# A change to a kernel

A Trainium2 kernel in raw Bass. Each change is traced through the code before it is run; then its result is given, and at the end why.

## The inputs

From the reference program:

~~~python
kernel_name = 'mk_decoder_preln_d1_seqx_r8_5bf762'
~~~

The reference program's inputs, by name, type and shape:

~~~text
x: float32 [32, 128, 128]
ctx_1024: float32 [32, 128, 128]
fside_Bx16xSxS2_0: float32 [32, 16, 128, 128]
fside_SxS2_0: float32 [128, 128]
mask_BxS2_bf0: bool [32, 128]
L0_attn_Wq: float32 [128, 128]
L0_attn_Wk: float32 [128, 128]
L0_attn_Wv: float32 [128, 128]
L0_attn_Wf: float32 [128, 256]
L0_attn_g_norm_w: float32 [32]
L0_attn_Wo: float32 [128, 128]
L0_xattn_Wq: float32 [128, 128]
L0_xattn_bq: float32 [128]
L0_xattn_Wk: float32 [128, 128]
L0_xattn_bk: float32 [128]
L0_xattn_Wv: float32 [128, 128]
L0_xattn_bv: float32 [128]
L0_xattn_Wo: float32 [128, 128]
L0_xattn_bo: float32 [128]
L0_ffn_wi: float32 [512, 128]
L0_ffn_bi: float32 [512]
L0_ffn_wo: float32 [128, 512]
L0_ffn_bo: float32 [128]
L0_ffn_lora_A: float32 [8, 16, 128]
L0_ffn_lora_B: float32 [8, 512, 16]
L0_ffn_gate_w: float32 [8, 128]
L0_ffn_gate_b: float32 [8]
~~~

## The kernel

This version passes the check below. Parts that the changes do not touch are left out, as marked.

~~~python
import concourse.bass as bass
from concourse import mybir
from contextlib import ExitStack
B, T, D = 32, 128, 128
GH, GK, GM = 4, 32, 64
XH, XD = 16, 8
XG = 4
NI = XH // XG
F, E, R = 512, 8, 16
FC = F // 128
PAIRS = B // 2
GROUP = 4
GROUPS = B // GROUP
# ... lines 14 to 16 left out
def need(engine, semaphore, count):
    if isinstance(count, int) and count <= 0:
        return
    engine.wait_ge(semaphore, count)
# ... lines 21 to 25 left out
def named(only):
    return lambda flag, name: flag and (only is None or name in only)
def upto(count, most):
    return min(count, most) if isinstance(count, int) else count
def decoder(nc, x, ctx_in, fside, amask, kmask, g_wq, g_wk, g_wv, g_wf, g_norm, g_wo,
# ... lines 31 to 35 left out
    with stack:
# ... lines 37 to 40 left out
        X = sb("X", [128, B, D])
# ... lines 42 to 75 left out
        kmask_sb = sb("kmask_sb", [128, B * 128], u8)
        la_raw = sb("la_raw", [128, 128])
        gw_raw = sb("gw_raw", [E, 128])
        woT = sb("woT", [128, FC, 128])
        laT = sb("laT", [128, 128])
        gwT = sb("gwT", [128, E])
        bi_col = sb("bi_col", [128, FC])
        neg_bi = sb("neg_bi", [128, FC])
# ... lines 84 to 87 left out
        before = sb("before", [128, E, E])
        P = sb("c_P", [128, 2, XH, 128])
        spare = P[:].rearrange("p q (n c) t -> p (q n) c t", c=FC)
# ... lines 91 to 93 left out
        NT = GROUP * 128
# ... lines 95 to 112 left out
        banks = stack.enter_context(nc.psum_tensor("banks", [128, 8, 512], fp32))
# ... lines 114 to 130 left out
        out_d = out.rearrange("b t d -> t b d")
        X_PARTS = ((0, 2), (2, 4), (4, 8), (8, 16), (16, 24), (24, 32))
        def bank(i):
            return banks[:, i, :]
        def x_part(sp, i):
            lo, hi = X_PARTS[i]
            sp.dma_start(X[:, lo:hi, :], x_d[:, lo:hi, :]).then_inc(s_x[i], 16)
        def setup_sync(sp):
            x_part(sp, 0)
            for src, lo in ((g_wq, 0), (g_wk, 128), (g_wf, 256)):
                sp.dma_start(g_wqkf[:, lo:lo + src.shape[1]], src).then_inc(s_gw, 16)
            sp.dma_start(g_wv_sb[:], g_wv).then_inc(s_gw, 16)
            x_part(sp, 1)
            sp.dma_start(wi_raw, wi.rearrange("(c p) d -> p c d", p=128)).then_inc(s_fw, 16)
            sp.dma_start(lb_in.rearrange("p c k -> p (c k)").rearrange("p (e n) -> p e n", e=E),
                         lora_b.rearrange("e (p c) r -> p e (c r)", c=FC)).then_inc(s_fw, 16)
            sp.dma_start(wo_raw, wo.rearrange("d (c f) -> d c f", c=FC)).then_inc(s_fw, 16)
            sp.dma_start(la_raw[:], lora_a.rearrange("e r d -> (e r) d")).then_inc(s_fw, 16)
            sp.dma_start(gw_raw[:], gate_w).then_inc(s_fw, 16)
            for c in range(FC):
                sp.dma_start(bi_col[:, c:c + 1], bi[c * 128:(c + 1) * 128, None]).then_inc(s_small, 16)
            sp.dma_start(fbo_row[:], bo[None, :]).then_inc(s_small, 16)
            sp.dma_start(gb_sb[:], gate_b[None, :].broadcast_to([128, E])).then_inc(s_small, 16)
            x_part(sp, 2)
            sp.dma_start(g_wo_raw[:], g_wo).then_inc(s_go, 16)
            for h in range(GH):
                sp.dma_start(g_norm_col[GK * h:GK * h + GK, :], g_norm[:, None]).then_inc(s_go, 16)
            for i in range(3, 6):
                x_part(sp, i)
            sp.dma_start(kmask_sb[:], kmask.rearrange("b s -> (b s)")[None, :].broadcast_to([128, B * 128])).then_inc(s_km, 16)
# ... lines 161 to 167 left out
        GW, GO, XW, FW, SMALL = 16 * 4, 16 * 5, 16 * 9, 16 * 5, 16 * (FC + 2)
# ... lines 169 to 201 left out
        def setup_lora(pool):
            pool.wait_ge(s_fw, FW)
            nc.gpsimd.tensor_copy(lb_raw.rearrange("p c (e r) -> p c e r", r=R),
                                  lb_in.rearrange("p c k -> p (c k)").rearrange("p (e c r) -> p c e r", e=E, c=FC)).then_inc(s_lb, 1)
# ... lines 206 to 218 left out
        def setup_tensor_1(pe):
            pe.wait_ge(s_fw, FW)
            turn_weights((bank(7)[:, 128 * c:128 * c + 128], wi_raw[:, c, :], ident[:]) for c in range(FC))
            turn_weights(((bank(3)[:, 0:128], la_raw[:], ident[:]), (bank(3)[:, 128:128 + E], gw_raw[:], ident[0:E, 0:E])))
            turn_weights((bank(5)[:, 128 * c:128 * c + 128], wo_raw[:, c, :], ident[:]) for c in range(FC))
            pe.wait_ge(s_lb, 1)
            places = bank(4).rearrange("k (p c) -> k c p", c=FC)
            turn_weights((places[:, c, :], lb_raw[:, c, :], ident[:]) for c in range(FC))
        def setup_tensor_2(pe):
# ... lines 228 to 233 left out
            for c in range(FC):
                nc.tensor.matmul(bank(6)[:, 128:256], bi_wide[:, c, :], woT[:, c, :], start=(c == 0), stop=False)
            nc.tensor.matmul(bank(6)[:, 128:256], twos[:], fbo_row[:], start=False, stop=True).then_inc(s_wT, 1)
        def setup_vector_0(dve):
# ... lines 238 to 243 left out
            nc.vector.tensor_copy(bi_wide, bi_col[:, :, None].broadcast_to([128, FC, 128])).then_inc(s_dconst, 1)
# ... lines 245 to 251 left out
        def setup_vector_1(dve):
            dve.wait_ge(s_wT, 4)
            nc.vector.tensor_copy(woT[:].rearrange("p i d -> p (i d)"), bank(5)).then_inc(s_wcopy, 1)
# ... lines 255 to 302 left out
        def inner(ap, n):
            return ap[:, :, None].broadcast_to([128, ap.shape[1], n])
        def gsa_tensor(pe, t, par, gate, turn, intra, mix, finish, ahead, only=None):
# ... lines 306 to 328 left out
            def values():
# ... lines 330 to 383 left out
            def outputs():
# ... lines 385 to 402 left out
            on = named(only)
            if on(intra, "attention"):
                attention()
            if on(mix, "turned"):
# ... lines 407 to 411 left out
            if on(intra, "logits"):
                slot_logits()
            if on(gate, "inputs"):
                x_turned()
            if on(mix, "mix"):
                slot_mix()
            if on(gate, "gates"):
                queries_keys_gates()
            if on(turn, "values"):
                values()
            if on(mix, "outputs"):
                outputs()
# ... lines 424 to 427 left out
        def gsa_normalise(act, p):
            need(act, G["neg"], p + 1)
            need(act, G["xTp"], p)
            for b in range(2):
                last = nc.scalar.activation(xn[:, b, :], X[:, 2 * p + b, :] if isinstance(p, int) else
                                            X[:, bass.ds(2 * p + b, 1), :].rearrange("p a d -> p (a d)"),
                                            ACT.Identity, bias=neg_mean[:, b:b + 1], scale=rstd[:, b:b + 1])
            last.then_inc(G["xn"], 1)
        def gsa_scalar(act, t, par, gate, turn, intra, mix, finish, ahead, only=None):
# ... lines 437 to 447 left out
            def logs():
                need(act, G["exp1"], t + 1)
                nc.scalar.activation(wk[:], wk[:], ACT.Ln, bias=1.0).then_inc(G["ln"], 1)
# ... lines 451 to 481 left out
            def outputs():
# ... lines 483 to 486 left out
            def root_logs():
# ... lines 488 to 490 left out
                nc.scalar.activation(rt[:], bank(2)[:, 0:256], ACT.Ln, bias=slot_eps[:, 0:1]).then_inc(G["rt"], 1)
            def roots():
# ... lines 493 to 496 left out
            on = named(only)
            if on(turn, "decays"):
                decays()
            if on(mix, "turned"):
                weights_turned()
            if on(finish, "roots"):
                root_logs()
            if on(turn, "gates"):
                sigmoids()
            if on(finish, "roots"):
                roots()
            if on(gate, "inputs"):
# ... lines 509 to 511 left out
            if on(ahead, "normalise"):
# ... lines 513 to 515 left out
            if on(gate, "gates"):
                absolutes()
            if on(gate, "gates"):
                exps()
            if on(gate, "gates"):
                logs()
            if on(mix, "outputs"):
                outputs()
# ... lines 524 to 533 left out
        def gsa_vector(dve, t, par, gate, turn, intra, mix, finish, ahead, only=None):
# ... lines 535 to 567 left out
            def slot_maxima():
# ... lines 569 to 574 left out
                nc.vector.tensor_tensor(lg[:], lgp, inner(mx[:], GM), ALU.subtract).then_inc(G["shift"], 1)
# ... lines 576 to 591 left out
            def values():
# ... lines 593 to 596 left out
            def add_to_stream():
                p = t - 4
                need(dve, G["y"], p + 1)
                x1 = X[:, bass.ds(2 * p, 2), :]
                nc.vector.tensor_tensor(x1, bank(3)[:, 0:256].rearrange("p (b d) -> p b d", b=2), x1, ALU.add).then_inc(G["x1"], 1)
            def statistics():
                gsa_stats(dve, t + 1)
            on = named(only)
            if on(intra, "attention"):
                causal_attention()
            if on(ahead, "statistics"):
                statistics()
            if on(turn, "silu"):
                silu()
            if on(intra, "logits"):
                slot_logits()
            if on(intra, "logits"):
# ... lines 614 to 616 left out
            if on(mix, "mix"):
                causal_mix()
            if on(intra, "sums"):
                slot_sums()
            if on(turn, "values"):
                values()
            if on(intra, "sums"):
                slot_sums_inverted()
            if on(finish, "stream"):
                add_to_stream()
            if on(gate, "gates"):
# ... lines 628 to 640 left out
        def gsa_pool(pool, t, par, gate, turn, intra, mix, finish, ahead, only=None):
# ... lines 642 to 664 left out
            def slot_weights():
# ... lines 666 to 669 left out
                nc.gpsimd.tensor_tensor(slots, slots, inner(ri[:], GM), ALU.mult).then_inc(G["pp"], 1)
            def roots_ahead():
                gsa_rstd(pool, t + 1)
            on = named(only)
            if on(ahead, "roots"):
                roots_ahead()
            if on(finish, "outputs"):
# ... lines 677 to 683 left out
            if on(mix, "squares"):
                squares()
        def gsa_peeled(tick, t, *only):
            tick(t, t % 2, *(0 <= t - k < PAIRS for k in (0, 1, 2, 3, 4, -1)), only or None)
        def gsa_loop(engine, tick):
            with engine.Fori(6, PAIRS - 2, 2) as t:
                tick(t, 0, True, True, True, True, True, True)
                tick(t + 1, 1, True, True, True, True, True, True)
# ... lines 692 to 709 left out
        C = {n: sem("c_" + n) for n in (
            "stats", "aggr", "vareps", "rstd", "xn", "Tp", "T", "qkp", "q", "k", "kbd", "cm", "fm",
            "sc", "tt", "ex", "ln", "rc", "pt", "ptD", "ptA", "pv", "oT", "vp", "yp", "v", "x2")}
# ... lines 713 to 718 left out
        def x_tensor(pe, m, q, norm, project, scores, attend, finish, only=None):
            n = 2 * m + q
            o = 1 - q
            def all_scores():
                need(pe, C["q"], n + 2)
                need(pe, C["kbd"], n + 2)
                need(pe, C["tt"], 4 * n + 4)
# ... lines 726 to 741 left out
            def values():
                need(pe, C["k"], min(n + 3, B) if isinstance(n, int) else n + 3)
                need(pe, C["q"], min(n + 3, B) if isinstance(n, int) else n + 3)
                nc.tensor.matmul(bank(0)[:, 128:256], xcT[:, o, 1, :], x_wT[:, 2, :], start=True, stop=True).then_inc(C["vp"], 1)
            def outputs():
# ... lines 747 to 770 left out
            on = named(only)
            if on(scores, "scores"):
                all_scores()
            if on(attend, "turned0"):
                weights_turned(0)
            if on(project, "inputs"):
                inputs_turned()
            if on(attend, "turned1"):
                weights_turned(1)
            if on(finish, "mix"):
# ... lines 781 to 783 left out
            if on(attend, "turned2"):
                weights_turned(2)
            if on(attend, "turned3"):
                weights_turned(3)
            if on(scores, "values"):
                values()
            if on(finish, "outputs"):
                outputs()
        def x_scalar(act, m, q, norm, project, scores, attend, finish, only=None):
            n = 2 * m + q
            o = 1 - q
            def exps(batch, par, i):
                need(act, C["tt"], 4 * batch + i + 1)
                for h in range(XG * i, XG * i + XG):
                    last = nc.scalar.activation(P[:, par, h, :], P[:, par, h, :], ACT.Exp, bias=mn[:, par, h:h + 1], scale=-1.0)
# ... lines 799 to 803 left out
            def queries():
                need(act, C["qkp"], n + 3)
                need(act, C["sc"], 4 * n + 4)
                nc.scalar.activation(qx[:, q, :], bank(0)[:, 0:128], ACT.Identity, bias=bq_col[:],
                                     scale=0.5 * float(XD) ** -0.5).then_inc(C["q"], 1)
            def keys():
                need(act, C["qkp"], n + 3)
                need(act, C["kbd"], n + 2)
                nc.scalar.activation(kx[:], bank(0)[:, 128:256], ACT.Identity, bias=bk_col[:]).then_inc(C["k"], 1)
# ... lines 813 to 824 left out
            on = named(only)
            if on(attend, "exps1"):
                exps(n, q, 1)
            if on(attend, "exps2"):
                exps(n, q, 2)
            if on(project, "inputs"):
                inputs_turned()
            if on(attend, "exps3"):
                exps(n, q, 3)
            if on(scores, "exps0"):
                exps(n + 1, o, 0)
            if on(finish, "sums"):
# ... lines 837 to 839 left out
            if on(finish, "sums"):
# ... lines 841 to 843 left out
            if on(attend, "turned3"):
                weights_turned()
        def x_row(m, q, k):
            n = 2 * m + q + k
            return X[:, n, :] if isinstance(n, int) else X[:, bass.ds(n, 1), :].rearrange("p a d -> p (a d)")
        def x_vector(dve, m, q, norm, project, scores, attend, finish, only=None):
            n = 2 * m + q
            o = 1 - q
            def score(i):
# ... lines 853 to 860 left out
                last.then_inc(C["tt"], 1)
            def statistics():
# ... lines 863 to 869 left out
            def normalise():
# ... lines 871 to 874 left out
            def masks():
                need(dve, C["fm"], n + 3)
                km = kmask_sb[:, bass.ds((n + 3) * T, T)]
                nc.vector.scalar_tensor_tensor(cm[:], km, -3.0e38, half_mask[:], ALU.mult, ALU.add).then_inc(C["cm"], 1)
            def outputs():
# ... lines 880 to 890 left out
            def values():
# ... lines 892 to 895 left out
            on = named(only)
            if on(norm, "statistics"):
                statistics()
            if on(scores, "scores0"):
                score(0)
            if on(attend, "turned0"):
                weights_turned(0)
            if on(scores, "scores1"):
                score(1)
            if on(attend, "turned1"):
                weights_turned(1)
            if on(scores, "scores2"):
                score(2)
            if on(norm, "aggregates"):
                aggregates()
            if on(scores, "scores3"):
                score(3)
            if on(finish, "outputs"):
                outputs()
            if on(attend, "turned2"):
                weights_turned(2)
            if on(finish, "stream"):
                add_to_stream()
            if on(scores, "values"):
                values()
            if on(norm, "normalise"):
                normalise()
            if on(norm, "masks"):
                masks()
        def x_pool(pool, m, q, norm, project, scores, attend, finish, only=None):
            n = 2 * m + q
            def roots():
# ... lines 928 to 933 left out
            def biases():
                need(pool, C["cm"], n + 3)
                need(pool, s_fs[q], 32 * (m + 2))
                need(pool, C["tt"], 4 * n + 4)
                nc.gpsimd.tensor_tensor(fm[:, q, :, :], fs[:, q, :, :], bc(cm[:], XH), ALU.add).then_inc(C["fm"], 1)
            def keys_apart():
                need(pool, C["k"], n + 3)
                need(pool, C["sc"], 4 * n + 4)
                nc.gpsimd.tensor_tensor(kbd[:, q, :, :], bc(kx[:], XG), inner(k_mask[:], 128), ALU.mult).then_inc(C["kbd"], 1)
            on = named(only)
# ... lines 944 to 947 left out
            if on(norm, "roots"):
                roots()
        def x_peeled(step, n, *only):
            step(n // 2, n % 2, *(0 <= n + k < B for k in (3, 2, 1, 0, -1)), only or None)
        def x_loop(engine, step):
            for n in range(4, B - 4):
                x_peeled(step, n)
        def x_loads(sp):
            def load(m, q):
                n = 2 * m + q
                need(sp, C["Tp"], n - 1)
                sp.dma_start(ctxb[:, q, :], ctx_in[bass.ds(n, 1)].rearrange("o s d -> (o s) d")).then_inc(s_ctx[q], 16)
                need(sp, C["fm"], n - 1)
                bias = fside[bass.ds(n, 1)].rearrange("o h t s -> (o t) h s")
                for half in range(2):
                    rows = slice(64 * half, 64 * half + 64)
                    sp.dma_start(fs[rows, q, :, :], bias[rows, :, :]).then_inc(s_fs[q], 16)
            load(0, 0)
            load(0, 1)
            with sp.Fori(1, B // 2, 1) as m:
# ... lines 968 to 975 left out
        ex = carve([128, GROUP, E])
        beats = carve([128, GROUP, E, E])
        ties = carve([128, GROUP, E, E])
        rank = carve([128, GROUP * E])
        top = carve([128, GROUP * E])
        den = carve([128, GROUP])
        rden = carve([128, GROUP])
        num = carve([128, GROUP])
        vs = carve([128, 2, GROUP])
        hot = carve([128, 2, GROUP, E * R])
        r1 = carve([128, FC, NT])
        hT = carve([128, FC, NT])
        us = carve([128, 2, NT]).bitcast(fp32r)
        y3 = carve([128, 2, GROUP, 128])
        gated_bias = carve([128, GROUP, 128])
        assert at[0] <= late
        M = {n: sem("f_" + n) for n in (
            "stats", "aggr", "vareps", "rstd", "xn", "Tp", "xT", "lg", "up", "uT", "l0", "mx", "sh", "ex", "fl", "gt", "eq",
            "eq2", "sum", "rank", "top", "et", "num", "den", "rden", "vs", "hot1", "hot", "hp", "um", "i1", "r1", "i2", "h",
# ... lines 995 to 1001 stand in the diff
                need(pe, M["uT"], t)
                for b in range(GROUP):
                    last = nc.tensor.transpose(bank(1)[:, 128 * b:128 * b + 128], xn3[:, b, :], ident[:])
                last.then_inc(M["Tp"], 1)
            def logits():
                need(pe, M["xT"], t + 1)
                need(pe, M["l0"], t)
                for b in range(GROUP):
                    last = nc.tensor.matmul(bank(4)[:, E * b:E * b + E], xT3[:, q, 128 * b:128 * b + 128], gwT[:],
                                            start=True, stop=True)
                last.then_inc(M["lg"], 1)
            def lora_inner():
                need(pe, M["xT"], t + 1)
                nc.tensor.matmul(bank(1), laT[:], xT3[:, q, :], start=True, stop=True).then_inc(M["up"], 1)
            def choices_turned():
                need(pe, M["hot"], t + 1)
                need(pe, M["um"], t)
                for w in range(2):
                    for b in range(GROUP):
                        last = nc.tensor.transpose(bank(5 + w)[:, 128 * b:128 * b + 128], hot[:, w, b, :], ident[:])
                last.then_inc(M["hp"], 1)
            def product(out, weight, moving, start, stop, **also):
                for k, (a, b) in enumerate(PASSES):
                    last = nc.tensor.matmul(out, weight[:, a, :], moving[:, b, :], start=start and k == 0,
                                            stop=stop and k == len(PASSES) - 1, **also)
                return last
            p, o = t - 1, 1 - q
            def first(c):
                need(pe, M["x_low"], p + 1)
                need(pe, M["h"], FC * p + c - 1)
                product(bank(2 + c % 2), wi_s[:, :, 128 * c:128 * c + 128], xs[:, o, :, :], True, False)
                need(pe, M["um"], p + 1)
                product(bank(2 + c % 2), lb_s[:, :, 128 * c:128 * c + 128], um[:, o, 0, :, :], False, True).then_inc(M["i1"], 1)
            def second(c):
# ... lines 1036 to 1041 stand in the diff
                for b in range(GROUP):
                    for c in range(FC):
# ... lines 1044 to 1071 stand in the diff
                need(act, M["i1"], FC * p + c + 1)
                need(act, M["h"], FC * (p - 1) + c + 1)
                nc.scalar.activation(r1[:, c, :], bank(2 + c % 2), ACT.Relu, bias=bi_col[:, c:c + 1]).then_inc(M["r1"], 1)
            def x_turned():
                need(act, M["Tp"], t + 1)
                need(act, M["x_low"], t - 1)
                nc.scalar.copy(xT3[:, q, :], bank(1)).then_inc(M["xT"], 1)
            def x_high():
                need(act, M["xT"], t + 1)
                need(act, M["i1"], FC * (t - 1))
                nc.scalar.copy(xs[:, q, HIGH, :], xT3[:, q, :]).then_inc(M["x_high"], 1)
            def lora_inner():
                need(act, M["up"], t + 1)
                need(act, M["u_low"], t)
                nc.scalar.copy(uT[:], bank(1)).then_inc(M["uT"], 1)
                need(act, M["uT"], t + 1)
                need(act, M["um"], t)
                nc.scalar.copy(us[:, HIGH, :], uT[:]).then_inc(M["u_high"], 1)
            def gate_exps():
# ... lines 1091 to 1111 stand in the diff
                g = t + k
                return X[:, GROUP * g:GROUP * g + GROUP, :] if isinstance(g, int) else X[:, bass.ds(GROUP * g, GROUP), :]
            def step(ins, name):
                ins.then_inc(M[name], 1)
                need(dve, M[name], t + 1)
            def statistics():
                need(dve, M["aggr"], GROUP * (t + 1))
                src = x3(1)
                for b in range(GROUP):
                    nc.vector.bn_stats(stats[:, b, :], src[:, b, :]).then_inc(M["stats"], 1)
                need(dve, M["vareps"], t + 1)
                hold(dve, M["stats"], GROUP * (t + 2), s_passed)
                for b in range(GROUP):
                    nc.vector.bn_aggr(meanvar[:, b, :], stats[:, b, :]).then_inc(M["aggr"], 1)
            def normalise():
                need(dve, M["rstd"], t + 2)
                need(dve, M["Tp"], t + 1)
                src = x3(1)
                for b in range(GROUP):
                    last = nc.vector.tensor_scalar(xn3[:, b, :], src[:, b, :], meanvar[:, b, 0:1], rstd[:, b:b + 1],
                                                   ALU.subtract, ALU.mult)
                last.then_inc(M["xn"], 1)
            def logits():
# ... lines 1135 to 1138 left out
                step(nc.vector.tensor_tensor(lgt[:], lgt[:], inner(rmx[:], E), ALU.subtract), "sh")
            def ranks():
# ... lines 1141 to 1152 left out
            def choices():
                need(dve, M["rank"], t + 1)
                need(dve, M["hp"], t)
                wide = inner(rank[:], R)
                h0 = hot[:, 0, :, :].rearrange("p b (e r) -> p (b e) r", r=R)
                h1 = hot[:, 1, :, :].rearrange("p b (e r) -> p (b e) r", r=R)
                step(nc.vector.tensor_scalar(h0, wide, 0.0, None, ALU.is_equal), "hot1")
                nc.vector.scalar_tensor_tensor(h1, wide, 1.0, h0, ALU.is_equal, ALU.subtract).then_inc(M["hot"], 1)
            def gates():
# ... lines 1162 to 1166 left out
                need(dve, M["num"], t + 1)
                need(dve, M["out"], t - 1)
                need(dve, M["bias"], t - 1)
                nc.vector.tensor_tensor(vs[:, q, :], num[:], rden[:], ALU.mult).then_inc(M["vs"], 1)
            def chosen_inner():
                need(dve, M["hp"], t + 1)
                need(dve, M["u_low"], t + 1)
                need(dve, M["i2"], FC * (t - 1))
                for w in range(2):
                    for part in (HIGH, LOW):
                        last = nc.vector.tensor_tensor(um[:, q, w, part, :], bank(5 + w), us[:, part, :], ALU.mult)
                last.then_inc(M["um"], 1)
            def hidden(c):
                need(dve, M["i2"], FC * p + c + 1)
                need(dve, M["y"], p)
                nc.vector.scalar_tensor_tensor(hT[:, c, :], bank(2 + c % 2), neg_bi[:, c:c + 1], r1[:, c, :],
                                               ALU.max, ALU.add).then_inc(M["h"], 1)
            def add_to_stream():
                old = x3(-1)
                need(dve, M["y"], p + 1)
# ... lines 1187 to 1219 stand in the diff
                need(pool, M["rstd"], t + 1)
                nc.gpsimd.tensor_tensor(vareps[:], meanvar[:, :, 1], eps_tile[:, 0:GROUP], ALU.add).then_inc(M["vareps"], 1)
                need(pool, M["vareps"], t + 2)
                need(pool, M["xn"], t + 1)
                nc.gpsimd.tensor_tensor(rstd[:], vareps[:], minus_half[:, 0:GROUP], ALU.pow).then_inc(M["rstd"], 1)
            def x_low():
                need(pool, M["x_high"], t + 1)
                nc.gpsimd.tensor_tensor(xs[:, q, LOW, :], xT3[:, q, :], xs[:, q, HIGH, :], ALU.subtract).then_inc(M["x_low"], 1)
            def u_low():
                need(pool, M["u_high"], t + 1)
                nc.gpsimd.tensor_tensor(us[:, LOW, :], uT[:], us[:, HIGH, :], ALU.subtract).then_inc(M["u_low"], 1)
            def output_bias():
                need(pool, M["vs"], t + 1)
                need(pool, M["added"], t)
                nc.gpsimd.tensor_tensor(gated_bias[:], bc(f_bias[:], GROUP), inner(vs[:, q, :], 128), ALU.mult).then_inc(M["bias"], 1)
# ... lines 1235 to 1249 stand in the diff
                tick(m, 1, True, True, True)
# ... lines 1251 to 1263 stand in the diff
            setup_sync(sp)
            x_loads(sp)
            f_stores(sp)
        @blk.gpsimd
        def _(pool):
            gsa = lambda *a: gsa_pool(pool, *a)
            cross = lambda *a: x_pool(pool, *a)
            experts = lambda *a: f_pool(pool, *a)
            setup_identity(pool)
            gsa_rstd(pool, 0)
            setup_slot_masks(pool)
            gsa_peeled(gsa, 0)
            setup_lora(pool)
            setup_constants(pool)
            for t in range(1, 6):
                gsa_peeled(gsa, t)
            gsa_loop(pool, gsa)
            for t in range(PAIRS - 2, PAIRS):
                gsa_peeled(gsa, t)
            pool.wait_ge(G["xn"], PAIRS)
            x_peeled(cross, -3)
            gsa_peeled(gsa, PAIRS)
            pool.wait_ge(s_xw, XW)
            pool.wait_ge(s_wcopy, 6)
            pool.wait_ge(s_dconst, 5)
            x_peeled(cross, -2)
            gsa_peeled(gsa, PAIRS + 1, "outputs")
            gsa_peeled(gsa, PAIRS + 1, "weights")
            x_peeled(cross, -1)
            gsa_peeled(gsa, PAIRS + 1, "squares")
            x_peeled(cross, 0)
            gsa_peeled(gsa, PAIRS + 2, "outputs", "squares")
            x_peeled(cross, 1)
            gsa_peeled(gsa, PAIRS + 3)
            for n in range(2, 4):
                x_peeled(cross, n)
            x_loop(pool, cross)
            for n in range(B - 4, B - 2):
                x_peeled(cross, n)
# ... lines 1303 to 1312 stand in the diff
                f_peeled(experts, t)
        @blk.scalar
        def _(act):
            gsa = lambda *a: gsa_scalar(act, *a)
            cross = lambda *a: x_scalar(act, *a)
            experts = lambda *a: f_scalar(act, *a)
            setup_loads(act)
            nc.scalar.preload_act_table_set("natural_log_exp_and_others")
            gsa_normalise(act, 0)
            for t in range(0, 2):
                gsa_peeled(gsa, t)
            act.wait_ge(s_const, 1)
            for t in range(2, 6):
                gsa_peeled(gsa, t)
            gsa_loop(act, gsa)
            for t in range(PAIRS - 2, PAIRS + 1):
                gsa_peeled(gsa, t)
            act.wait_ge(s_dconst, 5)
            act.wait_ge(s_xw, XW)
            gsa_peeled(gsa, PAIRS + 1, "turned", "roots")
            x_peeled(cross, -2)
            gsa_peeled(gsa, PAIRS + 1, "exps")
            x_peeled(cross, -1, "inputs", "keys", "queries")
            gsa_peeled(gsa, PAIRS + 2, "turned")
            gsa_peeled(gsa, PAIRS + 1, "outputs")
            x_peeled(cross, -1, "exps0")
            x_peeled(cross, 0, "exps1", "exps2")
            gsa_peeled(gsa, PAIRS + 2, "outputs")
            x_peeled(cross, 0, "exps3", "inputs", "keys", "queries", "exps0", "turned3")
            gsa_peeled(gsa, PAIRS + 2, "roots")
            x_peeled(cross, 1)
            gsa_peeled(gsa, PAIRS + 3)
            for n in range(2, 4):
                x_peeled(cross, n)
            x_loop(act, cross)
            for n in range(B - 4, B - 2):
                x_peeled(cross, n)
# ... lines 1350 to 1363 stand in the diff
        @blk.vector
        def _(dve):
            gsa = lambda *a: gsa_vector(dve, *a)
            cross = lambda *a: x_vector(dve, *a)
            experts = lambda *a: f_vector(dve, *a)
            dve.wait_ge(s_x[0], 16)
            gsa_stats(dve, 0)
            dve.wait_ge(s_x[1], 16)
            gsa(0, 0, False, False, False, False, False, True)
            setup_vector_0(dve)
            gsa(0, 0, True, False, False, False, False, False)
            dve.wait_ge(s_masks, 1)
            dve.wait_ge(s_x[2], 16)
            gsa(1, 1, False, True, False, False, False, True)
            setup_vector_1(dve)
            gsa(1, 1, True, False, False, False, False, False)
            setup_vector_2(dve)
            gsa_peeled(gsa, 2)
            dve.wait_ge(s_x[3], 16)
            gsa_peeled(gsa, 3)
# ... lines 1384 to 1392 left out
            x_peeled(cross, -3, "statistics", "aggregates")
            gsa_peeled(gsa, PAIRS)
            dve.wait_ge(s_km, 16)
            x_peeled(cross, -3, "normalise", "masks")
            gsa_peeled(gsa, PAIRS + 1, "attention")
            x_peeled(cross, -2, "statistics", "aggregates")
            gsa_peeled(gsa, PAIRS + 1, "logits")
            x_peeled(cross, -2, "normalise", "masks")
            gsa_peeled(gsa, PAIRS + 1, "sums")
            gsa_peeled(gsa, PAIRS + 1, "mix")
            x_peeled(cross, -1, "statistics", "aggregates", "scores0", "scores1", "scores2", "scores3")
            gsa_peeled(gsa, PAIRS + 2, "mix")
            gsa_peeled(gsa, PAIRS + 1, "stream")
            x_peeled(cross, -1, "values", "normalise", "masks")
            x_peeled(cross, 0)
            x_peeled(cross, 1)
            gsa_peeled(gsa, PAIRS + 2, "stream")
            x_peeled(cross, 2)
            gsa_peeled(gsa, PAIRS + 3)
            dve.wait_ge(G["x1"], PAIRS)
            x_peeled(cross, 3)
            x_loop(dve, cross)
            for n in range(B - 4, B - 2):
# ... lines 1416 to 1432 stand in the diff
        @blk.tensor
        def _(pe):
            gsa = lambda *a: gsa_tensor(pe, *a)
            cross = lambda *a: x_tensor(pe, *a)
            experts = lambda *a: f_tensor(pe, *a)
            pe.wait_ge(s_ident, 1)
            pe.wait_ge(s_gw, GW)
            gsa_peeled(gsa, 0)
            setup_tensor_0(pe)
            setup_tensor_1(pe)
            pe.wait_ge(s_masks, 1)
            pe.wait_ge(s_wcopy, 3)
            gsa_peeled(gsa, 1)
            setup_tensor_2(pe)
            pe.wait_ge(s_wcopy, 5)
            pe.wait_ge(s_dconst, 5)
            gsa_peeled(gsa, 2)
            pe.wait_ge(s_wcopy, 6)
            for t in range(3, 6):
                gsa_peeled(gsa, t)
# ... lines 1453 to 1458 left out
            gsa_peeled(gsa, PAIRS + 1, "logits", "mix")
            pe.wait_ge(G["shift"], PAIRS)
            pe.wait_ge(G["rt"], PAIRS - 2)
            x_peeled(cross, -1, "scores", "inputs", "queries")
            gsa_peeled(gsa, PAIRS + 2, "turned")
            gsa_peeled(gsa, PAIRS + 1, "outputs")
            x_peeled(cross, -1, "values")
            gsa_peeled(gsa, PAIRS + 2, "mix")
            gsa_peeled(gsa, PAIRS + 1, "project")
            gsa_peeled(gsa, PAIRS + 2, "outputs")
            pe.wait_ge(G["un"], PAIRS)
            x_peeled(cross, 0, "scores", "inputs", "turned0")
            pe.wait_ge(G["x1"], PAIRS - 2)
            x_peeled(cross, 0, "turned1", "queries", "turned2", "turned3", "values")
            pe.wait_ge(C["ptD"], 3)
            gsa_peeled(gsa, PAIRS + 2, "squares")
            x_peeled(cross, 1, "scores")
            pe.wait_ge(G["rt"], PAIRS - 1)
            x_peeled(cross, 1, "turned0", "inputs", "turned1", "mix", "queries", "turned2", "turned3", "values", "outputs")
            pe.wait_ge(C["ptD"], 6)
            gsa_peeled(gsa, PAIRS + 3, "squares")
            pe.wait_ge(C["ptA"], 2)
            gsa_peeled(gsa, PAIRS + 2, "project")
            x_peeled(cross, 2, "scores")
            pe.wait_ge(G["rt"], PAIRS)
            x_peeled(cross, 2, "turned0", "inputs")
            pe.wait_ge(G["x1"], PAIRS - 1)
            x_peeled(cross, 2, "turned1", "mix", "queries", "turned2", "turned3", "values", "outputs")
            pe.wait_ge(C["ptA"], 3)
            gsa_peeled(gsa, PAIRS + 3, "project")
            x_peeled(cross, 3, "scores", "turned0", "inputs")
            pe.wait_ge(G["x1"], PAIRS)
            x_peeled(cross, 3, "turned1", "mix", "queries", "turned2", "turned3", "values", "outputs")
# ... lines 1492 to 1508 stand in the diff
_INS = ['x', 'ctx_1024', 'fside_Bx16xSxS2_0', 'fside_SxS2_0', 'mask_BxS2_bf0', 'L0_attn_Wq', 'L0_attn_Wk', 'L0_attn_Wv',
        'L0_attn_Wf', 'L0_attn_g_norm_w', 'L0_attn_Wo', 'L0_xattn_Wq', 'L0_xattn_bq', 'L0_xattn_Wk', 'L0_xattn_bk',
        'L0_xattn_Wv', 'L0_xattn_bv', 'L0_xattn_Wo', 'L0_xattn_bo', 'L0_ffn_wi', 'L0_ffn_bi', 'L0_ffn_wo', 'L0_ffn_bo',
        'L0_ffn_lora_A', 'L0_ffn_lora_B', 'L0_ffn_gate_w', 'L0_ffn_gate_b']
def kernel(**inputs):
    import numpy as _np
    import concourse.bacc as _bacc
    from concourse import mybir as _mybir
    from concourse.bass_utils import run_bass_kernel_spmd as _run
    nc = _bacc.Bacc("TRN2", target_bir_lowering=False, num_devices=1)
    arrays, args = {}, []
    for name in _INS:
        a = _np.ascontiguousarray(inputs[name])
        arrays[f"in_{name}_dram"] = a
        args.append(nc.dram_tensor(f"in_{name}_dram", a.shape, _mybir.dt.from_np(a.dtype), kind="ExternalInput").ap())
    out = nc.dram_tensor("out_dram", (B, T, D), _mybir.dt.float32, kind="ExternalOutput").ap()
    decoder(nc, *args, out)
    r = _run(nc, [arrays], core_ids=[0])
    return r.results[0]["out_dram"]
~~~

## The check

Each version is built for the chip and then run in the instruction-level simulator with its race detector on. The run must end, and the outputs must be finite and agree with the reference within bounds. A version can fail by a data race, a semaphore race, a deadlock, NaN or inf, wrong values, a read of memory that it has not written, or a refusal by the build. The simulator fills memory that was never written with NaN and refuses most reads of bytes that still belong to an earlier tile.

## Change 1, to the kernel above

~~~diff
--- before.py
+++ after.py
@@ -995,7 +995,8 @@
             "y", "out", "bias", "added",
             "x_high", "x_low", "u_high", "u_low")}
         s_out = [sem(f"stored{i}") for i in range(2)]
-        def f_tensor(pe, m, q, norm, route, expert, parts=(0, 1, 2, 3)):
+        LAST_BANKS = (7, 0, 4, 1)
+        def f_tensor(pe, m, q, norm, route, expert, only=None):
             t = 2 * m + q
             def x_turned():
                 need(pe, M["xn"], t + 1)
@@ -1036,6 +1037,14 @@
                 need(pe, M["r1"], FC * p + c + 1)
                 product(bank(2 + c % 2), lb_s[:, :, 128 * c:128 * c + 128], um[:, o, 1, :, :], False, True,
                         skip_group_check=True).then_inc(M["i2"], 1)
+            def down_part(c):
+                need(pe, M["h"], FC * p + c + 1)
+                need(pe, M["out"], p)
+                for b in range(GROUP):
+                    last = nc.tensor.matmul(bank(LAST_BANKS[b])[:, 0:128], hT[:, c, 128 * b:128 * b + 128],
+                                            woT[:, c, :], start=(c == 0), stop=(c == FC - 1))
+                    if c == FC - 1:
+                        last.then_inc(M["y"], 1)
             def down():
                 need(pe, M["h"], FC * p + FC)
                 need(pe, M["out"], p)
@@ -1044,28 +1053,42 @@
                         last = nc.tensor.matmul(bank(7)[:, 128 * b:128 * b + 128], hT[:, c, 128 * b:128 * b + 128],
                                                 woT[:, c, :], start=(c == 0), stop=(c == FC - 1))
                 last.then_inc(M["y"], 1)
-            if route and 0 in parts:
+            if expert and not route:
+                first(0)
+                first(1)
+                second(0)
+                second(1)
+                first(2)
+                first(3)
+                down_part(0)
+                second(2)
+                second(3)
+                for c in range(1, FC):
+                    down_part(c)
+                return
+            on = named(only)
+            if on(route, "inputs"):
                 x_turned()
-            if expert:
+            if on(expert, "first"):
                 first(0)
-            if route and 1 in parts:
+            if on(route, "logits"):
                 logits()
-            if expert:
+            if on(expert, "experts"):
                 second(0)
                 first(1)
-            if route and 1 in parts:
+            if on(route, "logits"):
                 lora_inner()
-            if expert:
+            if on(expert, "experts"):
                 second(1)
                 first(2)
                 first(3)
                 second(2)
                 second(3)
-            if route and 2 in parts:
+            if on(route, "choices"):
                 choices_turned()
-            if expert:
+            if on(expert, "down"):
                 down()
-        def f_scalar(act, m, q, norm, route, expert, parts=(0, 1, 2, 3)):
+        def f_scalar(act, m, q, norm, route, expert, only=None):
             t = 2 * m + q
             p = t - 1
             def relu(c):
@@ -1091,21 +1114,22 @@
                 need(act, M["sh"], t + 1)
                 need(act, M["den"], t)
                 nc.scalar.activation(ex[:], lgt[:], ACT.Exp).then_inc(M["ex"], 1)
-            if route and 0 in parts:
+            on = named(only)
+            if on(route, "inputs"):
                 x_turned()
-            if expert:
+            if on(expert, "first"):
                 relu(0)
-            if route and 1 in parts:
+            if on(route, "logits"):
                 gate_exps()
-            if expert:
+            if on(expert, "experts"):
                 relu(1)
-            if route and 1 in parts:
+            if on(route, "logits"):
                 lora_inner()
                 x_high()
-            if expert:
+            if on(expert, "experts"):
                 relu(2)
                 relu(3)
-        def f_vector(dve, m, q, norm, route, expert, parts=(0, 1, 2, 3)):
+        def f_vector(dve, m, q, norm, route, expert, only=None):
             t = 2 * m + q
             p, o = t - 1, 1 - q
             def x3(k):
@@ -1187,33 +1211,41 @@
                 need(dve, M["added"], p + 1)
                 need(dve, s_out[o], 16 * (m + q))
                 for b in range(GROUP):
-                    last = nc.vector.scalar_tensor_tensor(y3[:, o, b, :], bank(7)[:, 128 * b:128 * b + 128], vs[:, o, b:b + 1],
+                    y = bank(7)[:, 128 * b:128 * b + 128]
+                    if not route:
+                        need(dve, M["y"], p + 1 + b)
+                        y = bank(LAST_BANKS[b])[:, 0:128]
+                    last = nc.vector.scalar_tensor_tensor(y3[:, o, b, :], y, vs[:, o, b:b + 1],
                                                           old[:, b, :], ALU.mult, ALU.add)
-                last.then_inc(M["out"], 1)
-            if norm and 0 in parts:
+                    if not route:
+                        last.then_inc(M["out"], 1)
+                if route:
+                    last.then_inc(M["out"], 1)
+            on = named(only)
+            if on(norm, "statistics"):
                 statistics()
-            if route and 1 in parts:
+            if on(route, "logits"):
                 logits()
-            if expert:
+            if on(expert, "experts"):
                 hidden(0)
-            if route and 1 in parts:
+            if on(route, "ranks"):
                 ranks()
-            if expert:
+            if on(expert, "experts"):
                 hidden(1)
-            if route and 1 in parts:
+            if on(route, "choices"):
                 choices()
-            if route and 2 in parts:
+            if on(route, "gates"):
                 gates()
-            if expert:
+            if on(expert, "experts"):
                 hidden(2)
                 hidden(3)
-            if route and 2 in parts:
+            if on(route, "inner"):
                 chosen_inner()
-            if norm and 3 in parts:
+            if on(norm, "normalise"):
                 normalise()
-            if expert:
+            if on(expert, "experts"):
                 add_to_stream()
-        def f_pool(pool, m, q, norm, route, expert, parts=(0, 1, 2, 3)):
+        def f_pool(pool, m, q, norm, route, expert, only=None):
             t = 2 * m + q
             def roots():
                 need(pool, M["aggr"], GROUP * (t + 2))
@@ -1235,15 +1267,17 @@
                 need(pool, M["bias"], t + 1)
                 x3 = X[:, bass.ds(GROUP * t, GROUP), :]
                 nc.gpsimd.tensor_tensor(x3, x3, gated_bias[:], ALU.add).then_inc(M["added"], 1)
-            if route and 1 in parts:
+            on = named(only)
+            if on(route, "inputs"):
                 x_low()
-            if norm and 0 in parts:
+            if on(norm, "roots"):
                 roots()
-            if route and 2 in parts:
+            if on(route, "inner"):
                 u_low()
+            if on(route, "bias"):
                 output_bias()
-        def f_peeled(tick, t, parts=(0, 1, 2, 3)):
-            tick(t // 2, t % 2, *(0 <= t + k < GROUPS for k in (1, 0, -1)), parts)
+        def f_peeled(tick, t, *names):
+            tick(t // 2, t % 2, *(0 <= t + k < GROUPS for k in (1, 0, -1)), names or None)
         def f_loop(engine, tick):
             with engine.Fori(1, GROUPS // 2 - 1, 1) as m:
                 tick(m, 0, True, True, True)
@@ -1251,13 +1285,14 @@
         def f_stores(sp):
             for q in range(2):
                 sp.sem_inc(s_out[q], 16)
-            with sp.Fori(0, GROUPS // 2, 1) as m:
-                for q in range(2):
-                    g = 2 * m + q
-                    sp.wait_ge(M["out"], g + 1)
-                    sp.dma_start(out_d[:, bass.ds(GROUP * g, GROUP), :], y3[:, q, :, :]).then_inc(s_out[q], 16)
-            for q in range(2):
-                sp.wait_ge(s_out[q], 16 * (GROUPS // 2 + 1))
+            for g in range(GROUPS - 1):
+                sp.wait_ge(M["out"], g + 1)
+                sp.dma_start(out_d[:, GROUP * g:GROUP * g + GROUP, :], y3[:, g % 2, :, :]).then_inc(s_out[g % 2], 16)
+            for b in range(GROUP):
+                sp.wait_ge(M["out"], GROUPS + b)
+                sp.dma_start(out_d[:, GROUP * (GROUPS - 1) + b, :], y3[:, 1, b, :]).then_inc(s_out[1], 16)
+            sp.wait_ge(s_out[0], 16 * (GROUPS // 2 + 1))
+            sp.wait_ge(s_out[1], 16 * (GROUPS // 2 + GROUP))
         blk = stack.enter_context(nc.Block())
         @blk.sync
         def _(sp):
@@ -1303,10 +1338,11 @@
             pool.wait_ge(C["xn"], B)
             f_peeled(experts, -1)
             x_peeled(cross, B - 2)
-            f_peeled(experts, 0, (0,))
-            f_peeled(experts, 0, (1,))
-            f_peeled(experts, 0, (2, 3))
-            x_peeled(cross, B)
+            pool.wait_ge(M["hot"], 1)
+            f_peeled(experts, 0, "inner")
+            f_peeled(experts, 0, "roots")
+            f_peeled(experts, 0, "inputs")
+            f_peeled(experts, 0, "bias")
             f_peeled(experts, 1)
             f_loop(pool, experts)
             for t in range(GROUPS - 2, GROUPS + 1):
@@ -1350,14 +1386,16 @@
             act.wait_ge(s_small, SMALL)
             act.wait_ge(G["x1"], PAIRS)
             f_peeled(experts, -1)
-            x_peeled(cross, B - 2)
-            f_peeled(experts, 0, (0,))
+            x_peeled(cross, B - 2, "exps1", "exps2", "exps3", "exps0", "sums")
             x_peeled(cross, B - 1, "exps1")
-            f_peeled(experts, 0, (1,))
-            x_peeled(cross, B - 1, "exps2", "exps3", "sums", "turned3")
-            f_peeled(experts, 0, (2, 3))
+            x_peeled(cross, B - 2, "turned3")
+            f_peeled(experts, 0, "inputs")
+            x_peeled(cross, B - 1, "exps2")
+            f_peeled(experts, 0, "logits")
+            x_peeled(cross, B - 1, "exps3", "sums", "turned3")
             x_peeled(cross, B)
-            f_peeled(experts, 1)
+            f_peeled(experts, 1, "first")
+            f_peeled(experts, 1, "inputs", "logits", "experts")
             f_loop(act, experts)
             for t in range(GROUPS - 2, GROUPS + 1):
                 f_peeled(experts, t)
@@ -1416,17 +1454,23 @@
                 x_peeled(cross, n)
             dve.wait_ge(C["xn"], B)
             dve.wait_ge(C["x2"], 2 * GROUP)
-            f_peeled(experts, -1)
-            x_peeled(cross, B - 2)
-            f_peeled(experts, 0, (0,))
+            f_peeled(experts, -1, "statistics")
+            x_peeled(cross, B - 2, "scores0", "turned0", "scores1", "turned1")
+            f_peeled(experts, -1, "normalise")
+            x_peeled(cross, B - 2, "scores2", "scores3", "outputs", "turned2", "values")
+            f_peeled(experts, 0, "logits")
+            x_peeled(cross, B - 2, "stream")
             x_peeled(cross, B - 1, "turned0")
-            f_peeled(experts, 0, (1,))
+            f_peeled(experts, 0, "ranks", "choices")
             x_peeled(cross, B - 1, "turned1", "outputs", "turned2", "stream")
-            f_peeled(experts, 0, (3,))
-            f_peeled(experts, 0, (2,))
-            x_peeled(cross, B)
+            f_peeled(experts, 0, "statistics")
+            f_peeled(experts, 0, "inner", "normalise")
+            x_peeled(cross, B, "outputs")
+            f_peeled(experts, 0, "gates")
+            f_peeled(experts, 1, "statistics")
+            x_peeled(cross, B, "stream")
             dve.wait_ge(C["x2"], B)
-            f_peeled(experts, 1)
+            f_peeled(experts, 1, "logits", "experts", "ranks", "choices", "gates", "inner", "normalise")
             f_loop(dve, experts)
             for t in range(GROUPS - 2, GROUPS + 1):
                 f_peeled(experts, t)
@@ -1492,17 +1536,24 @@
             x_loop(pe, cross)
             for n in range(B - 4, B - 2):
                 x_peeled(cross, n)
-            f_peeled(experts, -1)
-            x_peeled(cross, B - 2)
+            x_peeled(cross, B - 2, "scores", "turned0", "turned1", "mix", "turned2", "turned3", "values")
+            pe.wait_ge(C["tt"], 4 * B - 2)
+            f_peeled(experts, 0, "inputs")
+            x_peeled(cross, B - 1, "turned0")
+            x_peeled(cross, B - 2, "outputs")
+            f_peeled(experts, 0, "logits")
+            x_peeled(cross, B - 1, "turned1", "mix", "turned2")
             pe.wait_ge(C["tt"], 4 * B)
-            f_peeled(experts, 0, (0,))
-            x_peeled(cross, B - 1, "turned0")
-            f_peeled(experts, 0, (1,))
-            x_peeled(cross, B - 1, "turned1", "mix", "turned2", "turned3", "outputs")
-            f_peeled(experts, 0, (2,))
-            x_peeled(cross, B)
+            f_peeled(experts, 0, "choices")
+            x_peeled(cross, B - 1, "outputs")
+            x_peeled(cross, B - 1, "turned3")
+            x_peeled(cross, B, "mix")
+            f_peeled(experts, 1, "first")
+            f_peeled(experts, 1, "inputs")
+            x_peeled(cross, B, "outputs")
+            f_peeled(experts, 1, "logits", "experts", "choices")
             pe.wait_ge(C["x2"], B)
-            f_peeled(experts, 1)
+            f_peeled(experts, 1, "down")
             f_loop(pe, experts)
             for t in range(GROUPS - 2, GROUPS + 1):
                 f_peeled(experts, t)
~~~

### Trace

1. The hunks in order.
 - f_tensor: `parts` becomes `only`; `LAST_BANKS = (7, 0, 4, 1)` and `down_part(c)` are new; the tick with `expert and not route` (t = GROUPS = 8) takes a separate path that increments `M["y"]` four times.
 - f_scalar, f_vector and f_pool: stage names replace part numbers. `add_to_stream` in the last tick waits and increments per b. In f_pool the gating of `u_low` and `output_bias` is split.
 - f_stores: the Fori is unrolled, and the last group is stored as four DMAs on `s_out[1]`.
 - gpsimd, scalar, vector and tensor blocks: the seam between cross attention and experts is reordered.

2. Counts in the last tick. B = 32 and GROUP = 4, so GROUPS = 8. At t = 8: m = 4, q = 0, p = 7, o = 1. Flags: norm is 0 <= 9 < 8, false; route is 0 <= 8 < 8, false; expert is 0 <= 7 < 8, true. Earlier ticks t = 1..7 each add one to `y` and one to `out`, so both hold 7. `down_part` needs `M["out"]` >= 7, then raises `y` to 8, 9, 10, 11. Vector needs `p + 1 + b` = 8 + b for bank `LAST_BANKS[b]`, and the increments fire in b order at c = 3. Matmuls complete in program order, as the Trainium skill states for TensorE. Each b has its own bank, so b + 1's write never shares a bank with the read of b. This closes.

3. Does the f_vector line before the loop still hold? `need(dve, M["y"], p + 1)` is 8, met by b = 0. `out` becomes 8..11. The stores wait `GROUPS + b` = 8 + b. For g = 0..6 the wait is g + 1 = 1..7. The `s_out[1]` initial is 16, g = 1, 3, 5 bring 64, and four more DMAs bring 128 = 16 * (4 + 4). `s_out[0]`: 16 + 4 * 16 = 80 = 16 * 5. The vector's wait in the last tick is `16 * (m + q)` = 64 on `s_out[1]`, which is exact. Four DMAs then raise one semaphore, but the only later wait is the full sum of 128. This closes.

4. Is waiting on `s_out` at 16 * k unambiguous with the unrolled stores? The store of g waits on out g + 1, and out for g waits on s_out from g - 2. One DMA per semaphore is in flight except the last four. Shape: `out_d[:, 28 + b, :]` is [128, 128] and `y3[:, 1, b, :]` matches.

5. PE order in the last tick: first(0), first(1), second(0), second(1), first(2), first(3), down_part(0), second(2), second(3). `first(c)` needs `h` >= 4p + c - 1, so first(0) needs 27, first(1) needs 28, first(2) needs 29 and first(3) needs 30. At the start h = 28. Banks: first(0) uses bank 2 and first(1) uses bank 3. The old order put first(1) after second(0), with the same banks. first(2) reuses bank 2 and needs hidden(0), h >= 29; vector reaches hidden(0) once i2 >= 29, from second(0). first(3) needs h >= 30 after second(1). down_part(0) needs h >= 29. hidden(2) needs i2 >= 31 and writes `hT[:, 2]`. `r1` waits: second(c) needs r1 >= 28 + c + 1, from relu(c), which needs i1. ACT relu order is 0, 1, 2, 3 with nothing between. No cycle.

6. Do second(0) and second(1) accumulate onto the right bits? Bank 3 is opened by first(1) while bank 2 is pending. These are different banks, so first_mm in one leaves the other alone.

7. Last-tick banks 7, 0, 4, 1. Bank 1: its prior readers are x_turned, uT and x-high copies on ACT in tick 7. Bank 4: `lg` in tick 7, read by vector logits. Bank 0 was last used by cross attention. down_part waits `M["h"]` >= 29, and h is raised on vector after vector's tick 7, so bank 4's reader finished. Bank 1's last reader, ACT `lora_inner` copy, raises uT, which gates u_low, um, and then first(0). Bank 7's reader add_to_stream is covered by out >= 7. Bank 0's readers are cross-attention work, ended long before. Closed.

8. hT reuse: hidden in tick 8 needs `y` >= p = 7, which is all of tick 7's down. `hold` and vareps do not run. `vs[:, o]` is ready from tick 7. Closed.

9. Vector seam: `f_peeled(-1, "statistics")` then `"normalise"` separately. At t = -1, norm is 0 <= 0 and true, so both run. x_peeled(B-2) flags for n = 30: norm is 33 < 32, false; project 32, false; scores 31, true; attend and finish true. Vector stages listed: scores0, turned0, scores1, turned1, scores2, scores3, outputs, turned2, values, stream: complete. B - 1 = 31: scores false; attend and finish true: turned0, turned1, outputs, turned2, stream. n = 32: only finish. Outputs and stream are both issued. t = 0: logits, ranks, choices, statistics, inner, normalise, gates: complete. t = 1: all stages, but statistics goes before x_peeled(B, "stream").

10. Does statistics at t = 1 read rows before they are final? It reads group 2, rows 8..11. The x2 wait is 2*GROUP = 8 before -1 statistics and covers rows 0..7; rows 8..11 were updated by vector in cross attention, and vector is ordered after those updates through PE: "mix" waits on `x2` before it raises `pv`, and vector "outputs" waits on `pv`. `statistics` at t = 1 needs `aggr` >= 8 (done at t = 0) and `vareps` >= 2, raised by pool at t = 0 roots. It overwrites `meanvar`, which normalise at t = 0 reads: normalise precedes it on vector, and before bn_aggr the `hold` on `stats` >= 12 waits for the bn_stats issued after normalise. Closed.

11. Pool seam order: wait hot >= 1, then u_low, roots(0), x_low, output_bias. u_low needs `u_high` 1, from ACT lora_inner, which needs PE logits stage. roots(0) needs aggr >= 8, from vector statistics(0), placed after B - 1 "stream" and before inner. Inner needs u_low and `hp` 1, from PE choices_turned. Then normalise(0) needs rstd 2 from roots(0). x_low needs x_high 1, from ACT "logits". output_bias needs vs 1, from gates, after x_peeled(B, "outputs"). Removed `x_peeled(cross, B)` on pool: at n = 32 only finish is true; the printed pool stages use norm, and the lines 944 to 947 are left out, covering scores or keys, so nothing for finish is indicated. No cycle here. The wait on `hot` looks like a guard.

12. Overlay hazard: `ex`, `hot`, `us` and `y3` are carved over unseen storage. Which storage is used lies in left-out lines. ACT writes `uT` and `us` HIGH in "logits" of t = 0, now after B-1 exps2 and before exps3, whereas before it came after exps1 of B - 1. So ACT writes come later than before. Vector choices writes `hot` after turned0 of B - 1, as before; `logits` now moves before turned0 and B-2 stream, and writes `lgt`. PE `choices_turned` into banks 5 and 6 comes after turned2 of B - 1, and before outputs and turned3; formerly it followed both. Could bank 5 or 6 still be read by cross attention? `tt` >= 4*B is waited, which ends score reads of the score banks. Lines for weights_turned's banks are left out.

13. PE x_turned of experts t = 0 into bank 1 was guarded by `C["tt"]` >= 128; now it comes after 4*B - 2 = 126. tt counts score(i) completions, four per batch; 126 means scores 0 and 1 of batch 31 are read. The score of i fits banks in pairs or singles from the left-out lines; bank 1 would be free if held by score 0 or 1. logits into bank 4 runs before the 128 wait, yet ACT's `xT` follows. Need tt order: vector's scores2 comes after normalise(-1), which PE's inputs waits for through `xn`; logits on PE waits `xT`. If bank 4 belonged to score 3, logits would need tt 128; B-1 "turned0" and B-2 "outputs" lie between. B-1 "turned0" on PE precedes and needs exps0 of batch 31, thus score 0. B-2 "outputs" waits on vector outputs of B-2, after scores3 on vector, since yp needs the oT step; the order there is not fully printed.

14. ACT vs PE cycle test: ACT x_peeled(B-2, "exps1".."sums"), then B-1 exps1, B-2 turned3, inputs. PE B-2 turned3 precedes inputs, and "mix" precedes turned2. ACT exps0 and exps1 of B-1 need vector scores0 and 1, which come before turned1. PE turned1 needs ACT exps1. ACT "sums" needs batch n-1 mix, given by PE "mix". Vector normalise(-1) needs rstd from pool's f_peeled(-1), before x_peeled(B-2). Nothing loops. PE t = 1 "first" needs x_low 1 and um 1: pool x_low sits after roots(0), which needs statistics(0): available. PE t = 1 "inputs" needs `xn` 2, from normalise(0), before vector's x_peeled(B, "outputs"), which needs PE mix(B), issued earlier. PE "outputs"(B) follows; vector "stream"(B) follows gates. gates needs ex, num and rank. No cycle.

15. Bank 7 in t = 1: `down` now waits x2 >= 32 alone, directly before it, while first, inputs and logits in banks 2, 3, 1 and 4 run before x2 = 32. first(0) and first(1) touch banks 2 and 3; "outputs"(B) of cross writes its bank after first. yp's bank and oT's bank are unprinted; vp is in bank 0.

16. Forecast: counts, store totals and last-tick banks agree, and the seam has no cycle. The riskiest access is the early write of bank 1 under `pe.wait_ge(C["tt"], 4 * B - 2)`, together with bank 4 before the full count; the deliberate count of 126 fits a score bank freed by the first two scores, though the bank map is left out. A pass is likelier, with a bank race as the remaining risk.

Verdict before the run: it passes the check (chance of passing: 70 in 100).

### Result

The version passed the check.

## Why change 1 passed

A near version failed with a data race:

~~~text
PsumBankConflict: PSUM bank conflict (core 0): DVE READ(banks) and the earlier PE WRITE(banks) both use PSUM bank 7, partitions 0-31, and nothing orders them: the earlier instruction is PE instruction #3233 and engine DVE is only synchronized with PE instructions through #3230.
Prior Instruction I-10040 :  PE Matmult out=[dt.float32@banks_set+3968:[[4096, 128], [1, 128]]] in=[dt.float32@woT_set+384:[[512, 128], [1, 128]], dt.float32@shared_set+7704:[[18432, 128], [1, 128]]] start_tensor_calc=False stop_tensor_calc=True tile_size=(128, 128) tile_position=(0, 0)  update:S[f_y]++1
[cut]
~~~

From that version to this one:

~~~diff
--- before.py
+++ after.py
@@ -996,4 +996,5 @@
             "x_high", "x_low", "u_high", "u_low")}
         s_out = [sem(f"stored{i}") for i in range(2)]
+        LAST_BANKS = (7, 0, 4, 1)
         def f_tensor(pe, m, q, norm, route, expert, only=None):
             t = 2 * m + q
@@ -1041,6 +1042,6 @@
                 need(pe, M["out"], p)
                 for b in range(GROUP):
-                    last = nc.tensor.matmul(bank(7)[:, 128 * b:128 * b + 128], hT[:, c, 128 * b:128 * b + 128],
-                                            woT[:, c, :], start=(c == 0), stop=(c == FC - 1), skip_group_check=True)
+                    last = nc.tensor.matmul(bank(LAST_BANKS[b])[:, 0:128], hT[:, c, 128 * b:128 * b + 128],
+                                            woT[:, c, :], start=(c == 0), stop=(c == FC - 1))
                     if c == FC - 1:
                         last.then_inc(M["y"], 1)
@@ -1211,7 +1212,9 @@
                 need(dve, s_out[o], 16 * (m + q))
                 for b in range(GROUP):
+                    y = bank(7)[:, 128 * b:128 * b + 128]
                     if not route:
                         need(dve, M["y"], p + 1 + b)
-                    last = nc.vector.scalar_tensor_tensor(y3[:, o, b, :], bank(7)[:, 128 * b:128 * b + 128], vs[:, o, b:b + 1],
+                        y = bank(LAST_BANKS[b])[:, 0:128]
+                    last = nc.vector.scalar_tensor_tensor(y3[:, o, b, :], y, vs[:, o, b:b + 1],
                                                           old[:, b, :], ALU.mult, ALU.add)
                     if not route:
~~~

The last tick is the place that could most easily have broken. `down_part` raises `M["y"]` once per b, so the vector engine starts reading b = 0 while PE is still writing the later parts. At t = 8, p = 7, the four raises give 8, 9, 10, 11, and `need(dve, M["y"], p + 1 + b)` orders only the parts up to b.

That is safe because `bank(LAST_BANKS[b])[:, 0:128]` gives each part its own bank: 7, 0, 4, 1. The reader of part b and the writer of part b + 1 then share no bank.

The near version had the same per-part waits but wrote and read `bank(7)[:, 128 * b:128 * b + 128]`. Its message says so: DVE reads bank 7, PE instruction #3233 writes bank 7 with `update:S[f_y]++1`, and DVE is synchronized only through #3230. The columns are disjoint, but the bank is one.

The rule is in the message and in the Trainium skill's PSUM page: engines are kept apart by bank and quadrant, not by address. The same page has `first_mm` clear the bits of the whole bank, so four groups interleaved over c in one bank would also lose partial sums on the chip (not run). The separate banks remove that as well.

The trace in hindsight. The forecast was right. Step 2 decided it: "Each b has its own bank, so b + 1's write never shares a bank with the read of b."

Step 7 is false in counting the x-high copy among bank 1's readers: `x_high` copies from `xT3[:, q, :]`, and on ACT only `x_turned` and the `uT` copy read `bank(1)`. Its conclusion stands, since the `uT` copy is the last reader. Step 13's count of 126 is right: batch 31 starts after 4 * 31 = 124 and ends at 128, so 126 means its scores 0 and 1 are done; only the bank assignment is a guess.

Steps 11, 12, 13 and 15 rested on left-out lines (carve storage, score banks, the cross-attention output banks). The pass settles those doubts for the simulator only. Step 7 gave bank 0's readers as ended "long before" without a quoted wait.

To carry over. When a completion signal is split so that a reader starts on one part while TensorE still writes the next, check that the parts lie in different PSUM banks or quadrants, since disjoint columns of one bank and quadrant still conflict.
